# A change to a kernel

A Trainium2 kernel in raw Bass. Each change is traced through the code before it is run; then its result is given, and at the end why.

## The inputs

From the reference program:

~~~python
kernel_name = 'mk_adaln_ffn_d2_seqx_r4_6e4a70'
~~~

The reference program's inputs, by name, type and shape:

~~~text
x: float32 [64, 64, 256]
cond_512: float32 [64, 128]
L0_cond_weight: float32 [256, 256]
L0_cond_bias: float32 [256]
L0_cond_affine_w: float32 [256, 128]
L0_cond_affine_b: float32 [256]
L0_ffn_w1: float32 [1024, 256]
L0_ffn_conv_w: float32 [1024, 1, 3]
L0_ffn_conv_b: float32 [1024]
L0_ffn_w2: float32 [256, 1024]
L1_cond_W_dec: float32 [128, 7710]
L1_cond_b_dec: float32 [7710]
L1_cond_V: float32 [30, 256]
L1_ffn_W_fc: float32 [1024, 256]
L1_ffn_ln_w: float32 [1024]
L1_ffn_ln_b: float32 [1024]
L1_ffn_W_proj: float32 [256, 1024]
~~~

## The kernel

This version passes the check below. Parts that the changes do not touch are left out, as marked.

~~~python
from contextlib import ExitStack
import concourse.bass as bass
from concourse import mybir
F32 = mybir.dt.float32
F32R = mybir.dt.float32r
BF16 = mybir.dt.bfloat16
ALU = mybir.AluOpType
ACT = mybir.ActivationFunctionType
AX_X = mybir.AxisListType.X
P = 128
ROUND = 12582912.0
def adaln_ffn_program(
    nc: bass.Bass,
    x: bass.AP,
    x_t: bass.AP,
    cond_t: bass.AP,
    style_w: bass.AP,
    style_b: bass.AP,
    mod_w: bass.AP,
    mod_bias: bass.AP,
    w1_t: bass.AP,
    conv_w: bass.AP,
# ... lines 23 to 34 left out
):
    TOKENS, C = x.shape
    BATCHES = cond_t.shape[1]
    SEQ = TOKENS // BATCHES
    HID = w1_t.shape[2]
    RANK = dec_b.shape[2]
    CK = C // P
    HC = HID // P
    GT = 512
    GROUPS = TOKENS // GT
    GB = GT // SEQ
    TT = GT // P
    KP = 32
    WN = HID * C
    UNITS = CK * KP // 8
    GAIN = float(P) ** -0.5
    POOL_MUL = 4
    DVE_MUL = HC - POOL_MUL
    FIRST_LOOP = 2
    LAST_LOOP = GROUPS - 2
    with ExitStack() as ctx:
        def sb(name, shape, dt=F32):
            return ctx.enter_context(nc.sbuf_tensor(name, shape, dt))
        def pb(name, shape):
            return ctx.enter_context(nc.psum_tensor(name, shape, F32))
        def sem(name):
            return ctx.enter_context(nc.semaphore(name))
# ... lines 62 to 72 left out
        w2q = sb("w2q", [P, HC, C], BF16)
# ... lines 74 to 112 left out
        square = sb("square", [P, 4, GT])
# ... lines 114 to 153 left out
        demod_ready = sem("demod_ready")
# ... lines 155 to 163 left out
        xq_lo_ready = sem("xq_lo_ready")
# ... lines 165 to 173 left out
        scale_ready = sem("scale_ready")
# ... lines 175 to 180 left out
        x1t_psum = sem("x1t_psum")
        x1t_ready = sem("x1t_ready")
        u_taken = sem("u_taken")
        z_psum = sem("z_psum")
        z_high = sem("z_high")
        z_split = sem("z_split")
        f_psum = sem("f_psum")
        gelu_done = sem("gelu_done")
        square_done = sem("square_done")
        square_added = sem("square_added")
        proj_psum = sem("proj_psum")
        ln_step = sem("ln_step")
        rstd_ready = sem("rstd_ready")
        def wait_past(eng, s, n):
            if not isinstance(n, int) or n > 0:
                eng.wait_ge(s, n)
        def num(g):
            j, s = g
            return s if isinstance(j, int) and j == 0 else 2 * j + s
        def half_of(g):
            j, s = g
            return s // 2 if isinstance(j, int) and j == 0 else j + s // 2
        def schedule(eng, step):
            for i in range(-1, FIRST_LOOP):
                step(0, i)
            with eng.Fori(FIRST_LOOP // 2, LAST_LOOP // 2) as j:
                step(j, 0)
                step(j, 1)
            for i in range(LAST_LOOP, GROUPS + 2):
                step(0, i)
        def stages(j, s):
            def at(d):
                if isinstance(j, int) and not 0 <= s + d < GROUPS:
                    return None
                return (j, s + d)
            return at(2), at(1), at(0), at(-1), at(-2)
        block = ctx.enter_context(nc.Block())
        @block.sync
        def _(sp):
# ... lines 220 to 226 left out
            sp.dma_start(raw["w1"], w1_t.rearrange("p a b -> p (a b)")).then_inc(ld_w["w1"], 16)
            sp.dma_start(raw["w2"], w2_t.rearrange("p a b -> p (a b)")).then_inc(ld_w["w2"], 16)
            sp.dma_start(convw_s[:, :, :], conv_w).then_inc(ld_conv, 16)
            sp.dma_start(convb_s[:, :], conv_b).then_inc(ld_conv, 16)
            sp.dma_start(xt_in[:, 1, :, :], x_t[:, :, GT:2 * GT]).then_inc(ld_xt[1], 16)
            sp.dma_start(raw["fc"], fc_t.rearrange("p a b -> p (a b)")).then_inc(ld_w["fc"], 16)
            sp.dma_start(raw["proj"], proj_t.rearrange("p a b -> p (a b)")).then_inc(ld_w["proj"], 16)
            sp.dma_start(decw_s, dec_w).then_inc(ld_dec, 16)
# ... lines 235 to 256 left out
            with sp.Fori(0, GROUPS // 2 - 2) as j:
                for s in range(2):
                    load_xt((j, s + 4))
                    store((j, s))
            with sp.Fori(GROUPS // 2 - 2, GROUPS // 2) as j:
                for s in range(2):
                    store((j, s))
            sp.wait_ge(stored, 16 * GROUPS)
        @block.gpsimd
        def _(pool):
            nc.gpsimd.memset(ident[:, :], 0.0).then_inc(consts_ready, 1)
            nc.gpsimd.memset(ones[:, :], 1.0).then_inc(consts_ready, 1)
            nc.gpsimd.memset(minus_half[:, :], -0.5).then_inc(consts_ready, 1)
            nc.gpsimd.memset(u_all[:, :, :, RANK:KP], 0.0).then_inc(consts_ready, 1)
            nc.gpsimd.memset(wst[:, :, C:C + 1], 1.0).then_inc(consts_ready, 1)
            nc.gpsimd.memset(wst[:, :, C + 1:C + 2], -1.0).then_inc(consts_ready, 1)
            pool.wait_ge(consts_ready, 6)
            nc.gpsimd.affine_select(out=ident[:, :], in_=ident[:, :], compare_op=ALU.not_equal, fill=1.0,
                                    base=0, pattern=[[-1, P]], channel_multiplier=1).then_inc(consts_ready, 1)
            def modulate(g):
                n = num(g)
                pool.wait_ge(ld_xt[g[1] % 2], 16 * (half_of(g) + 1))
                pool.wait_ge(setup_dve, 2)
                wait_past(pool, y_psum, 2 * n)
                for k in range(CK):
                    nc.gpsimd.tensor_tensor(
                        xm[:, k, :].rearrange("p (b t) -> p b t", b=GB),
                        xt_in[:, g[1] % 2, k, :].rearrange("p (b t) -> p b t", b=GB),
                        style[:, k, bass.ds(n * GB, GB)].unsqueeze(2).broadcast_to([P, GB, SEQ]),
                        ALU.mult).then_inc(xm_ready, 1)
                pool.wait_ge(setup_dve, 5)
                nc.gpsimd.tensor_copy(
                    sel[:, :].rearrange("p (b t) -> p b t", b=GB),
                    ident2[:, bass.ds(n * GB, GB)].bitcast(F32).unsqueeze(2).broadcast_to([P, GB, SEQ])).then_inc(sel_ready, 1)
            def quantise_proj():
                w = raw["proj"]
                pool.wait_ge(wscale_step, 5 + 4 * 3 + 3)
                nc.gpsimd.tensor_scalar(w, w, wstat[:, 3, 2:3], ROUND, ALU.mult, ALU.add).then_inc(proj_quant, 1)
                pool.wait_ge(proj_quant, 1)
                nc.gpsimd.tensor_scalar(w, w, -ROUND, 1.0, ALU.add, ALU.mult).then_inc(proj_quant, 1)
                pool.wait_ge(proj_quant, 2)
                nc.gpsimd.tensor_scalar(w, w, 1.0, -1.0, ALU.min, ALU.max).then_inc(proj_quant, 1)
                pool.wait_ge(proj_quant, 3)
                pool.wait_ge(ld_ln, 48)
                for c in range(HC):
                    nc.gpsimd.tensor_scalar(wst[:, c, 0:C], w[:, c * C:(c + 1) * C], lnw_s[:, c:c + 1], 0.0,
                                            ALU.mult, ALU.add).then_inc(proj_quant, 1)
            def inverse_root(g, t):
                pool.wait_ge(ln_step, 3 * (TT * num(g) + t) + 3)
                nc.gpsimd.tensor_tensor(rstd[:, t:t + 1], ln_stat[:, t, 4:5], minus_half[:, :], ALU.pow)\
                  .then_inc(rstd_ready, 1)
            def add_squares(g, chunks):
                n = num(g)
                total = square_sum[:, g[1] % 2, :]
                for c in chunks:
                    pool.wait_ge(square_done, HC * n + c + 1)
                    if c == 1:
                        nc.gpsimd.tensor_tensor(total, square[:, 0, :], square[:, 1, :], ALU.add)\
                          .then_inc(square_added, 1)
                    else:
                        pool.wait_ge(square_added, (HC - 1) * n + c - 1)
                        nc.gpsimd.tensor_tensor(total, total, square[:, c % 4, :], ALU.add)\
                          .then_inc(square_added, 1)
            def keep_x1(g):
                n = num(g)
                pool.wait_ge(l1_tables, 2)
                for t in range(TT):
                    pool.wait_ge(x1_ready, TT * n + t + 1)
                    nc.gpsimd.tensor_tensor(xs[:, bass.ds(n * TT * C + t * C, C)], x1[:, t, :], lnb_proj[:, :],
                                            ALU.add).then_inc(x1_kept, 1)
            def scale_hidden(g):
                n = num(g)
                pool.wait_ge(scale_ready, n + 1)
                for c in range(DVE_MUL, HC):
                    nc.gpsimd.tensor_tensor(hid[:, c, :], hid[:, c, :], scale_b[:, :], ALU.mult).then_inc(mul_pool, 1)
            def step(j, s):
                a2, a, b, d, e = stages(j, s)
                if a2 is not None:
                    modulate(a2)
                if isinstance(j, int) and s == 0:
                    quantise_proj()
                if d is not None:
                    keep_x1(d)
                if e is not None:
                    inverse_root(e, 0)
                if b is not None:
                    scale_hidden(b)
                if e is not None:
                    inverse_root(e, 1)
                if d is not None:
                    add_squares(d, range(1, 3))
                if e is not None:
                    inverse_root(e, 2)
                if d is not None:
                    add_squares(d, range(3, HC - 2))
                if e is not None:
                    inverse_root(e, 3)
                if d is not None:
                    add_squares(d, range(HC - 2, HC))
            modulate((0, 0))
            schedule(pool, step)
        @block.scalar
        def _(act):
            act.wait_ge(setup_dve, 4)
            nc.scalar.activation(demod_b[:, 0, 0:C], demod_b[:, 1, 0:C], ACT.Sqrt).then_inc(setup_act, 1)
            def weight_sum(n, name):
                act.wait_ge(ld_w[name], 16)
                nc.scalar.activation(hq[:, 0:4, :].rearrange("p a b -> p (a b)"), raw[name], ACT.Abs,
                                     accum_out=wsum[:, n:n + 1]).then_inc(wsum_ready, 1)
                act.wait_ge(wsum_ready, n + 1)
            def centre_tap(n, c):
                act.wait_ge(h_psum, HC * n + c + 1)
                wait_past(act, hq_ready, HC // 2 * n)
                act.wait_ge(ld_conv, 32)
                nc.scalar.activation(hid[:, c, :], hbank[c % 4][:, :], ACT.Identity, bias=convb_s[:, c:c + 1],
                                     scale=convw_s[:, c, 1:2]).then_inc(tap1_done, 1)
            def silu(n, c):
                act.wait_ge(conv_done, HC * n + c + 1)
                nc.scalar.activation(hid[:, c, :], hid[:, c, :], ACT.Silu).then_inc(silu_done, 1)
            def take_demod(g, u):
                n = num(g)
                act.wait_ge(demod_psum, 2 * n + u + 1)
                wait_past(act, y_scaled, 2 * n)
                if isinstance(n, int) and n == 0:
                    act.wait_ge(setup_dve, 12)
                nc.scalar.activation(demod_b[:, u, :], gbank[0][:, :], ACT.Copy).then_inc(demod_ready, 1)
            def gelu_chunk(g, c):
                n, p = num(g), g[1] % 2
                act.wait_ge(f_psum, HC * n + c + 1)
                if c == 0:
                    act.wait_ge(l1_tables, 2)
                nc.scalar.activation(gelu[:, p, c, :], hbank[c % 4][:, :], ACT.Gelu).then_inc(gelu_done, 1)
            def square_chunk(g, c):
                n, p = num(g), g[1] % 2
                act.wait_ge(gelu_done, HC * n + c + 1)
                if c >= 4:
                    act.wait_ge(square_added, (HC - 1) * n + max(c - 4, 1))
                else:
                    wait_past(act, square_added, (HC - 1) * n)
                nc.scalar.activation(square[:, c % 4, :], gelu[:, p, c, :], ACT.Square).then_inc(square_done, 1)
            def gelus(g, chunks):
                for c in chunks:
                    gelu_chunk(g, c)
                    if c > chunks[0]:
                        square_chunk(g, c - 1)
                square_chunk(g, chunks[-1])
            def take_x1t(g):
                n = num(g)
                for k in range(CK):
                    act.wait_ge(x1t_psum, 2 * n + k + 1)
                    wait_past(act, z_psum, n)
                    nc.scalar.activation(x1_t[:, k, :], gbank[k][:, :], ACT.Copy).then_inc(x1t_ready, 1)
            def high_z(g):
                n = num(g)
                act.wait_ge(z_psum, n + 1)
                wait_past(act, f_psum, HC * n)
                nc.scalar.activation(z_parts[:, :], gbank[1][:, :], ACT.Copy).then_inc(z_high, 1)
            def take_u(g):
                n = num(g)
                act.wait_ge(u_copied, UNITS)
                wait_past(act, z_psum, n)
                for k in range(CK):
                    nc.scalar.activation(
# ... lines 420 to 422 left out
            def take_scale(g):
                n = num(g)
                act.wait_ge(scale_psum, n + 1)
                wait_past(act, hq_ready, HC // 2 * n)
                nc.scalar.activation(scale_b[:, :], gbank[0][:, :], ACT.Copy).then_inc(scale_ready, 1)
            def high_xq(g):
                n = num(g)
                for k in range(CK):
                    act.wait_ge(xqt_psum, 2 * n + k + 1)
                    wait_past(act, h_psum, HC * n)
                    nc.scalar.activation(xq_hi[:, k, :], gbank[k][:, :], ACT.Copy).then_inc(xq_hi_ready, 1)
            def step(j, s):
                _, a, b, d, e = stages(j, s)
                setup = s if isinstance(j, int) else None
                if setup == 0:
                    act.wait_ge(wquant_step, 6)
                for c in range(HC):
                    if b is not None:
                        centre_tap(num(b), c)
                        if c >= 2:
                            silu(num(b), c - 2)
                    if c in (1, 3) and a is not None:
                        take_demod(a, c // 2)
                if b is not None:
                    silu(num(b), HC - 2)
                    silu(num(b), HC - 1)
                if setup == -1:
                    weight_sum(2, "fc")
                    weight_sum(3, "proj")
                if d is not None:
                    take_x1t(d)
                    high_z(d)
                if b is not None:
                    take_scale(b)
                if d is not None:
                    gelus(d, range(0, HC // 2))
                if a is not None:
                    high_xq(a)
                if d is not None:
                    gelus(d, range(HC // 2, HC))
                if b is not None:
                    take_u(b)
            weight_sum(0, "w1")
            weight_sum(1, "w2")
            schedule(act, step)
        @block.vector
        def _(dve):
# ... lines 470 to 507 left out
            dve.wait_ge(wscale_step, 5)
            def weight_scale(n):
                done = 5 + 4 * n
                dve.wait_ge(wtotal_ready, n + 1)
                nc.vector.tensor_scalar(wstat[:, n, 0:1], pbank[n % 2][:, 0:1], 1.0 / WN, None, ALU.mult)\
                  .then_inc(wscale_step, 1)
                dve.wait_ge(wscale_step, done + 1)
                if n < 2:
                    nc.vector.tensor_scalar(wstat[:, n, 1:2], wstat[:, n, 0:1], 1e-5, None, ALU.max)\
                      .then_inc(wscale_step, 1)
                else:
                    nc.vector.tensor_scalar(wstat[:, n, 1:2], wstat[:, n, 0:1], 1e-6, None, ALU.add)\
                      .then_inc(wscale_step, 1)
                dve.wait_ge(wscale_step, done + 2)
                nc.vector.reciprocal(wstat[:, n, 2:3], wstat[:, n, 1:2]).then_inc(wscale_step, 1)
                dve.wait_ge(wscale_step, done + 3)
                nc.vector.reciprocal(wstat[:, n, 3:4], wstat[:, n, 2:3]).then_inc(wscale_step, 1)
                dve.wait_ge(wscale_step, done + 4)
            def ternary(n, name, to):
                w = raw[name]
                nc.vector.tensor_scalar(w, w, wstat[:, n, 2:3], ROUND, ALU.mult, ALU.add).then_inc(wquant_step, 1)
                dve.wait_ge(wquant_step, 3 * n + 1)
                nc.vector.tensor_scalar(w, w, -ROUND, 1.0, ALU.add, ALU.min).then_inc(wquant_step, 1)
                dve.wait_ge(wquant_step, 3 * n + 2)
                nc.vector.tensor_scalar(to, w, -1.0, None, ALU.max).then_inc(wquant_step, 1)
            def decoder_unit(unit):
                k, r = divmod(unit, KP // 8)
                r *= 8
                m = min(8, RANK - r)
                dve.wait_ge(ld_dec, 64)
                dve.wait_ge(u_ready, unit + 1)
                nc.vector.tensor_tensor(
                    u_all[:, k, :, r:r + m].rearrange("p b r -> p r b"),
                    pbank[unit % 2][:, 0:m * BATCHES].rearrange("p (r b) -> p r b", r=m),
                    decb_s[:, k, r:r + m].unsqueeze(2).broadcast_to([P, m, BATCHES]),
                    ALU.add).then_inc(u_copied, 1)
            def decoder_last():
                dve.wait_ge(u_ready, UNITS + 1)
                nc.vector.tensor_tensor(u_last, pbank[0][:, 0:P], declb_s, ALU.add).then_inc(u_last_step, 1)
                dve.wait_ge(u_last_step, 1)
                nc.vector.tensor_copy(u_last_parts[:, :], u_last).then_inc(u_last_step, 1)
                dve.wait_ge(u_last_step, 2)
                nc.vector.tensor_tensor(u_last_parts[64:128, :], u_last[64:128, :],
                                        u_last_parts[64:128, :].bitcast(F32), ALU.subtract)\
                  .then_inc(u_last_step, 1)
            def combined_weight():
                for m in range(2):
                    cols = slice(m * GT, (m + 1) * GT)
                    dve.wait_ge(g_ready, m + 1)
                    nc.vector.tensor_copy(g_parts[:, cols], pbank[m][:, :]).then_inc(wquant_step, 1)
                    dve.wait_ge(wquant_step, 9 + 3 * m + 1)
                    for q in (1, 3):
                        rows = slice(q * KP, q * KP + KP)
                        nc.vector.tensor_tensor(g_parts[rows, cols], pbank[m][rows, :],
                                                g_parts[rows, cols].bitcast(F32), ALU.subtract)\
                          .then_inc(wquant_step, 1)
            def norm_tables():
                dve.wait_ge(lnsum_ready, 1)
                nc.vector.tensor_scalar(wst_mean[:, :], pbank[0][:, 0:C], -1.0 / HID, None, ALU.mult)\
                  .then_inc(l1_tables, 1)
                nc.vector.tensor_copy(lnb_proj[:, :], pbank[0][:, C:2 * C]).then_inc(l1_tables, 1)
                dve.wait_ge(l1_tables, 1)
                nc.vector.tensor_tensor(wst[:, :, 0:C], wst[:, :, 0:C],
                                        wst_mean[:, :].unsqueeze(1).broadcast_to([P, HC, C]), ALU.add)\
                  .then_inc(pbank_free, 2)
            def demodulate(g, u):
                n = num(g)
                dve.wait_ge(y_psum, 2 * n + u + 1)
                dve.wait_ge(demod_ready, 2 * n + u + 1)
                wait_past(dve, xqt_psum, 2 * n)
                nc.vector.tensor_tensor(y[:, 2 * u:2 * u + 2, :].rearrange("p t c -> p (t c)"), gbank[1][:, :],
                                        demod_b[:, u, :], ALU.mult).then_inc(y_scaled, 1)
            def clip(g):
                n = num(g)
                dve.wait_ge(y_scaled, 2 * n + 2)
                nc.vector.tensor_scalar(y[:, :, :], y[:, :, :], 256.0, -256.0, ALU.min, ALU.max)\
                  .then_inc(y_clipped, 1)
                dve.wait_ge(y_clipped, n + 1)
                nc.vector.tensor_reduce(y_stat[:, 0, :], y[:, :, :], AX_X, ALU.max,
                                        apply_absolute_value=True).then_inc(y_maxed, 1)
            def quantise(g):
                n = num(g)
                dve.wait_ge(y_maxed, n + 1)
                nc.vector.tensor_scalar(y_stat[:, 1, :], y_stat[:, 0, :], 1e-5, None, ALU.max).then_inc(y_scale, 1)
                dve.wait_ge(y_scale, 5 * n + 1)
                nc.vector.reciprocal(y_stat[:, 2, :], y_stat[:, 1, :]).then_inc(y_scale, 1)
                dve.wait_ge(y_scale, 5 * n + 2)
                nc.vector.tensor_scalar(y_stat[:, 3, :], y_stat[:, 2, :], 127.0, None, ALU.mult).then_inc(y_scale, 1)
                dve.wait_ge(y_scale, 5 * n + 3)
                nc.vector.reciprocal(y_stat[:, 4, :], y_stat[:, 3, :]).then_inc(y_scale, 1)
                for t in range(TT):
                    nc.vector.tensor_scalar(y[:, t, :], y[:, t, :], y_stat[:, 3, t:t + 1], ROUND, ALU.mult,
                                            ALU.add).then_inc(y_rounded, 1)
                    if t == 0:
                        dve.wait_ge(y_scale, 5 * n + 4)
                        nc.vector.tensor_scalar(y_back[:, :], y_stat[:, 4, :], wstat[:, 0, 3:4], None, ALU.mult)\
                          .then_inc(y_scale, 1)
                dve.wait_ge(y_scale, 5 * n + 5)
                for t in range(TT):
                    dve.wait_ge(y_rounded, TT * n + t + 1)
                    nc.vector.tensor_scalar(y[:, t, :], y[:, t, :], -ROUND, y_back[:, t:t + 1], ALU.add,
                                            ALU.mult).then_inc(xq_ready, 1)
            def low_parts(g):
                n = num(g)
                for k in range(CK):
                    dve.wait_ge(xq_hi_ready, 2 * n + k + 1)
                    wait_past(dve, h_psum, HC * n)
                    nc.vector.tensor_tensor(xq_lo[:, k, :], gbank[k][:, :], xq_hi[:, k, :].bitcast(F32),
                                            ALU.subtract).then_inc(xq_lo_ready, 1)
            def tap0(n, c):
                dve.wait_ge(tap1_done, HC * n + c + 1)
# ... lines 619 to 629 left out
            def hidden_max(g):
                n = num(g)
                dve.wait_ge(silu_done, HC * n + HC)
                wait_past(dve, max_t_psum, n)
                nc.vector.tensor_reduce(hid_max[:, :], hid[:, :, :].rearrange("p c t -> p t c"), AX_X, ALU.max,
                                        apply_absolute_value=True).then_inc(hid_maxed, 1)
            def hidden_scale(g):
# ... lines 637 to 639 left out
                nc.vector.tensor_reduce(h_stat[:, 0, :], gbank[0][:, :].rearrange("p (t q) -> p t q", t=TT), AX_X,
                                        ALU.max).then_inc(h_scale, 1)
                dve.wait_ge(h_scale, 6 * n + 1)
                nc.vector.tensor_scalar(h_stat[:, 1, :], h_stat[:, 0, :], 1e-5, None, ALU.max).then_inc(h_scale, 1)
                dve.wait_ge(h_scale, 6 * n + 2)
                nc.vector.reciprocal(h_stat[:, 2, :], h_stat[:, 1, :]).then_inc(h_scale, 1)
# ... lines 646 to 652 left out
            def hidden_quantise(g):
                n = num(g)
                def rounded(c):
# ... lines 656 to 659 left out
                    nc.vector.tensor_scalar(hq[:, c:c + 2, :], hid[:, c:c + 2, :], ROUND, -ROUND, ALU.add, ALU.add)\
                      .then_inc(hq_ready, 1)
                dve.wait_ge(scale_ready, n + 1)
                wait_past(dve, w2_psum, 2 * n)
                for c in range(0, DVE_MUL, 2):
# ... lines 665 to 669 left out
            def residual(g, u):
                n = num(g)
                dve.wait_ge(h_scale, 6 * n + 6)
                dve.wait_ge(ld_x, 16 * GROUPS)
                for t in range(2 * u, 2 * u + 2):
                    dve.wait_ge(w2_psum, 2 * n + u + 1)
                    wait_past(dve, x1t_psum, 2 * n)
                    wait_past(dve, x1_kept, TT * n)
                    nc.vector.scalar_tensor_tensor(
                        out=x1[:, t, :], in0=gbank[t // 2][:, (t % 2) * C:(t % 2 + 1) * C], scalar=h_back[:, t:t + 1],
                        in1=xs[:, bass.ds(n * TT * C + t * C, C)], op0=ALU.mult, op1=ALU.add).then_inc(x1_ready, 1)
            def split_z(g):
                n = num(g)
                dve.wait_ge(z_high, n + 1)
                nc.vector.tensor_tensor(z_parts[64:128, :], gbank[1][64:128, :], z_parts[64:128, :].bitcast(F32),
                                        ALU.subtract).then_inc(z_split, 1)
            def ln_tile(g, t):
                n = num(g)
                at = 3 * (TT * n + t)
                dve.wait_ge(proj_psum, TT * n + t + 1)
                nc.vector.tensor_scalar(ln_stat[:, t, 0:3], pbank[t % 2][:, C:C + 3], 1.0 / HID, None, ALU.mult)\
                  .then_inc(ln_step, 1)
                dve.wait_ge(ln_step, at + 1)
                nc.vector.scalar_tensor_tensor(out=ln_stat[:, t, 3:4], in0=ln_stat[:, t, 0:1],
                                               scalar=ln_stat[:, t, 1:2], in1=ln_stat[:, t, 2:3], op0=ALU.mult,
                                               op1=ALU.add).then_inc(ln_step, 1)
                dve.wait_ge(ln_step, at + 2)
                nc.vector.tensor_scalar(ln_stat[:, t, 4:5], ln_stat[:, t, 3:4], 0.0, 1e-5, ALU.max, ALU.add)\
                  .then_inc(ln_step, 1)
            def finish_tile(g, t):
                n = num(g)
                dve.wait_ge(rstd_ready, TT * n + t + 1)
                dve.wait_ge(x1_kept, TT * n + t + 1)
                xo = xs[:, bass.ds(n * TT * C + t * C, C)]
                nc.vector.scalar_tensor_tensor(out=xo, in0=pbank[t % 2][:, 0:C], scalar=rstd[:, t:t + 1], in1=xo,
                                               op0=ALU.mult, op1=ALU.add)\
                  .then_inc(pbank_free, 1)
            def conv(g, chunks):
                n = num(g)
                for c in chunks:
# ... lines 710 to 714 left out
            def step(j, s):
                _, a, b, d, e = stages(j, s)
                setup = s if isinstance(j, int) else None
                if setup == 0:
                    weight_scale(2)
                    weight_scale(3)
                for c in range(HC):
                    if b is not None:
                        conv(b, [c])
                    if setup == 0:
                        decoder_unit(c)
                    if c in (1, 3) and a is not None:
                        demodulate(a, c // 2)
                    if c in (5, 6) and d is not None:
                        residual(d, c - 5)
                if a is not None:
                    clip(a)
                if setup == 0:
                    decoder_last()
                    ternary(2, "fc", raw["fc"])
                if b is not None:
                    hidden_max(b)
                if e is not None:
                    ln_tile(e, 0)
                    finish_tile(e, 0)
                if b is not None:
                    hidden_scale(b)
                if d is not None:
                    split_z(d)
                if e is not None:
                    ln_tile(e, 1)
                if a is not None:
                    quantise(a)
                if e is not None:
                    finish_tile(e, 1)
                if setup == 0:
                    combined_weight()
                if b is not None:
                    hidden_quantise(b)
                if setup == -1:
                    weight_scale(1)
                    ternary(1, "w2", w2q[:, :, :].rearrange("p a b -> p (a b)"))
                if e is not None:
                    ln_tile(e, 2)
                if a is not None:
                    low_parts(a)
                if setup == 0:
                    norm_tables()
                if e is not None:
                    finish_tile(e, 2)
                    ln_tile(e, 3)
                    finish_tile(e, 3)
            weight_scale(0)
            ternary(0, "w1", w1q[:, :, :].rearrange("p a b -> p (a b)"))
            schedule(dve, step)
        @block.tensor
        def _(pe):
# ... lines 772 to 784 left out
            mm.then_inc(setup_pe, 1)
            def weight_total(n):
                pe.wait_ge(wsum_ready, n + 1)
                pe.wait_ge(consts_ready, 7)
                if n >= 2:
                    pe.wait_ge(wscale_step, 5 + 4 * (n - 2) + 1)
                nc.tensor.matmul(pbank[n % 2][:, 0:1], ones[:, :], wsum[:, n:n + 1], start=True, stop=True)\
                  .then_inc(wtotal_ready, 1)
            def decoder_unit(unit):
                k, r = divmod(unit, KP // 8)
                r *= 8
                pe.wait_ge(ld_dec, 64)
                if unit < 2:
                    pe.wait_ge(wscale_step, 5 + 4 * (2 + unit) + 1)
                else:
                    pe.wait_ge(u_copied, unit - 1)
                for q in range(min(8, RANK - r)):
                    mm = nc.tensor.matmul(pbank[unit % 2][:, q * BATCHES:(q + 1) * BATCHES],
                                          decw_s[:, r + q, k * P:(k + 1) * P], cond_s[:, 0:BATCHES],
                                          start=True, stop=True)
                mm.then_inc(u_ready, 1)
            def decoder_last():
                pe.wait_ge(u_copied, UNITS - 1)
                nc.tensor.matmul(pbank[0][:, 0:P], cond_s[:, :], declw_s, start=True, stop=True)\
                  .then_inc(u_ready, 1)
            def combined_weight():
                pe.wait_ge(ld_ln, 48)
                pe.wait_ge(wquant_step, 9)
                pe.wait_ge(u_copied, UNITS)
                pe.wait_ge(u_last_step, 1)
                w = raw["fc"].rearrange("p (k n) -> p k n", k=CK)
                for m in range(2):
                    for k in range(CK):
                        mm = nc.tensor.matmul(pbank[m][:, :], v_s[:, k, :], w[:, k, m * GT:(m + 1) * GT],
                                              start=(k == 0), stop=(k == CK - 1))
                    mm.then_inc(g_ready, 1)
            def norm_tables():
                pe.wait_ge(wquant_step, 15)
                pe.wait_ge(proj_quant, 3 + HC)
                for c in range(HC):
                    nc.tensor.matmul(pbank[0][:, 0:C], ones[:, :], wst[:, c, 0:C], start=(c == 0), stop=(c == HC - 1))
                for c in range(HC):
                    mm = nc.tensor.matmul(pbank[0][:, C:2 * C], lnb_s[:, c:c + 1].broadcast_to([P, P]),
                                          raw["proj"][:, c * C:(c + 1) * C], start=(c == 0), stop=(c == HC - 1))
                mm.then_inc(lnsum_ready, 1)
            def modulated(g, u):
                n = num(g)
                pe.wait_ge(sel_ready, n + 1)
                if isinstance(n, int) and n == 0:
                    pe.wait_ge(setup_dve, 12)
                if u == 0:
                    wait_past(pe, xq_lo_ready, 2 * n)
                else:
                    pe.wait_ge(demod_ready, 2 * n + 1)
                for h in range(2):
                    t = 2 * u + h
                    pick = sel[:, t * P:(t + 1) * P]
                    mm = nc.tensor.matmul(gbank[0][:, h * C:(h + 1) * C], pick, demod_parts[:, :],
                                          start=True, stop=True)
                mm.then_inc(demod_psum, 1)
                pe.wait_ge(xm_ready, CK * n + CK)
                if u == 1:
                    pe.wait_ge(y_scaled, 2 * n + 1)
                for h in range(2):
                    t = 2 * u + h
                    pick = sel[:, t * P:(t + 1) * P]
                    o = gbank[1][:, h * C:(h + 1) * C]
                    for k in range(CK):
                        nc.tensor.matmul(o, xm[:, k, t * P:(t + 1) * P], modw_s[:, k, :], start=(k == 0),
                                         stop=False)
                    mm = nc.tensor.matmul(o, pick, bias_parts[:, :], start=False, stop=True)
                mm.then_inc(y_psum, 1)
            def transpose_xq(g):
                n = num(g)
                pe.wait_ge(xq_ready, TT * n + TT)
                for k in range(CK):
                    if k == 0:
                        wait_past(pe, demod_ready, 2 * n + 2)
                        wait_past(pe, scale_ready, n)
                    else:
                        pe.wait_ge(y_scaled, 2 * n + 2)
                        wait_past(pe, z_split, n - 1)
                    for t in range(TT):
                        mm = nc.tensor.transpose(gbank[k][:, t * P:(t + 1) * P], y[:, t, k * P:(k + 1) * P],
                                                 ident[:, :])
                    mm.then_inc(xqt_psum, 1)
            def hidden(g, c, after_gelu):
                n = num(g)
                if c == 0:
                    pe.wait_ge(xq_lo_ready, 2 * n + 2)
                    if isinstance(n, int) and n == 0:
                        pe.wait_ge(wquant_step, 3)
# ... lines 877 to 884 left out
                    mm = nc.tensor.matmul(hbank[c % 4][:, :], w1q[:, k, c * P:(c + 1) * P], q[:, k, :],
                                          start=(m == 0), stop=(m == len(parts) - 1))
                mm.then_inc(h_psum, 1)
            def transpose_max(g):
                n = num(g)
                pe.wait_ge(hid_maxed, n + 1)
                wait_past(pe, x1t_ready, 2 * n)
                if isinstance(n, int) and n == 0:
                    pe.wait_ge(demod_ready, 4)
                for t in range(TT):
                    mm = nc.tensor.transpose(gbank[0][:, t * P:(t + 1) * P], hid_max[:, t * P:(t + 1) * P],
                                             ident[:, :])
                mm.then_inc(max_t_psum, 1)
            def spread_scale(g):
                n = num(g)
# ... lines 900 to 904 left out
            def second(g, u):
                n = num(g)
                if u == 0:
                    if isinstance(n, int) and n == 0:
                        pe.wait_ge(wquant_step, 6)
                    pe.wait_ge(hq_ready, HC // 2 * (n + 1))
                if not isinstance(n, int) or n + 2 < GROUPS:
                    pe.wait_ge(y_scaled if u else demod_ready, 2 * (n + 2) + 2)
                elif n + 1 < GROUPS:
                    pe.wait_ge(xq_lo_ready, 2 * (n + 1) + 2)
                else:
                    pe.wait_ge(z_split if u else scale_ready, n if u else n + 1)
                for h in range(2):
                    t = 2 * u + h
                    for c in range(HC):
                        mm = nc.tensor.matmul(gbank[u][:, h * C:(h + 1) * C], hq[:, c, t * P:(t + 1) * P],
                                              w2q[:, c, :], start=(c == 0), stop=(c == HC - 1))
                mm.then_inc(w2_psum, 1)
            def transpose_x1(g):
# ... lines 924 to 930 left out
            def low_rank(g):
                n = num(g)
                pe.wait_ge(x1t_ready, 2 * n + 2)
                pe.wait_ge(u_taken, 2 * n + 2)
                if isinstance(n, int) and n == 0:
# ... lines 936 to 945 left out
                mm.then_inc(z_psum, 1)
            def fc(g, chunks, after_conv):
                n = num(g)
                if isinstance(n, int) and n == 0:
                    pe.wait_ge(wquant_step, 15)
                for c in chunks:
                    if c == 0:
                        pe.wait_ge(z_split, n + 1)
                    if c >= 4:
                        pe.wait_ge(gelu_done, HC * n + c - 3)
                    elif after_conv:
                        pe.wait_ge(conv_done, HC * (n + 1) + c + 5)
                    else:
                        wait_past(pe, gelu_done, HC * (n - 1) + c + 5)
                        wait_past(pe, conv_done, HC * n + c + 5)
                    nc.tensor.matmul(hbank[c % 4][:, :], g_parts[:, c * P:(c + 1) * P], z_parts[:, :], start=True,
                                     stop=True).then_inc(f_psum, 1)
            def project(g, t, chunks):
                n, p = num(g), g[1] % 2
                pj = pbank[t % 2]
                for c in chunks:
                    if c == 0:
                        pe.wait_ge(gelu_done, HC * n + HC)
                        pe.wait_ge(pbank_free, TT * n + t + 1)
                    nc.tensor.matmul(pj[:, 0:C + 2], gelu[:, p, c, t * P:(t + 1) * P], wst[:, c, :],
                                     start=(c == 0), stop=(c == HC - 1))
                if HC - 1 in chunks:
                    pe.wait_ge(square_added, (HC - 1) * n + HC - 1)
                    nc.tensor.matmul(pj[:, C + 2:C + 3], square_sum[:, p, t * P:(t + 1) * P], ones[:, 0:1], start=True,
                                     stop=True).then_inc(proj_psum, 1)
            def step(j, s):
                _, a, b, d, e = stages(j, s)
                setup = s if isinstance(j, int) else None
                place = [0]
                def fill(n):
                    if e is not None:
                        for m in range(place[0], place[0] + n):
                            project(e, m // HC, [m % HC])
                    place[0] += n
                for c in range(HC):
                    if b is not None:
                        hidden(b, c, not isinstance(j, int) or s >= 2)
                    if setup == 0:
                        decoder_unit(c)
                    if c in (1, 3) and a is not None:
                        modulated(a, c // 2)
                    if c in (4, 5) and d is not None:
                        second(d, c - 4)
                fill(5)
                if d is not None:
                    transpose_x1(d)
                fill(4)
                if setup == 0:
                    decoder_last()
                if d is not None:
                    low_rank(d)
                fill(2)
                if b is not None:
                    transpose_max(b)
                fill(4)
                if b is not None:
                    spread_scale(b)
                for c in range(4):
                    if d is not None:
                        fc(d, [c], b is not None)
                    fill(2)
                if setup == 0:
                    combined_weight()
                if a is not None:
                    transpose_xq(a)
                if setup == 0:
                    norm_tables()
                if setup == -1:
                    weight_total(2)
                    weight_total(3)
                for c in range(4, HC):
                    if d is not None:
                        fc(d, [c], b is not None)
                    fill(2)
                fill(TT * HC - place[0])
            weight_total(0)
            weight_total(1)
            schedule(pe, step)
def _layout(i):
    import numpy as np
# ... lines 1031 to 1039 left out
    def quarters(a):
# ... lines 1041 to 1043 left out
        return np.ascontiguousarray(np.tile(padded, (1,) * (a.ndim - 1) + (4,)))
# ... lines 1045 to 1068 left out
def kernel(**inputs):
# ... lines 1070 to 1075 left out
    for name, a in _layout(inputs).items():
        arrays[f"in_{name}"] = a
        args[name] = nc.dram_tensor(f"in_{name}", a.shape, _mybir.dt.from_np(a.dtype), kind="ExternalInput").ap()
    shape = _np.asarray(inputs["x"]).shape
    args["out"] = nc.dram_tensor("out", (shape[0] * shape[1], shape[2]), F32, kind="ExternalOutput").ap()
# ... lines 1081 to 1084 left out
~~~

## The check

Each version is built for the chip and then run in the instruction-level simulator with its race detector on. The run must end, and the outputs must be finite and agree with the reference within bounds. A version can fail by a data race, a semaphore race, a deadlock, NaN or inf, wrong values, a read of memory that it has not written, or a refusal by the build. The simulator fills memory that was never written with NaN and refuses most reads of bytes that still belong to an earlier tile. The race detector takes semaphore waits and drains, with what follows from them, as order. Queue order serves between TensorE's matmuls and transposes, except in the row-tile case below; on another engine it does not order a compute instruction's write after an earlier compute instruction's read, whatever the distance. It also counts as data races, when nothing orders them, two engines on one PSUM bank and 32-partition quadrant, reads included; two matmuls from different row tiles of one tiling mode into one bank and quadrant; and two Pool instructions in which different Q7 cores both read or both write the same 16 partitions, the cores being counted from each operand's start partition. A wait on an engine's compute instruction covers its earlier compute instructions. Most reads of SBUF or PSUM bytes last written under another tensor's name are refused, padding included.

## Change 1, to the kernel above

~~~diff
--- before.py
+++ after.py
@@ -187,7 +187,7 @@
         f_psum = sem("f_psum")
         gelu_done = sem("gelu_done")
         square_done = sem("square_done")
-        square_added = sem("square_added")
+        square_used = sem("square_used")
         proj_psum = sem("proj_psum")
         ln_step = sem("ln_step")
         rstd_ready = sem("rstd_ready")
@@ -267,6 +267,7 @@
             nc.gpsimd.memset(ident[:, :], 0.0).then_inc(consts_ready, 1)
             nc.gpsimd.memset(ones[:, :], 1.0).then_inc(consts_ready, 1)
             nc.gpsimd.memset(minus_half[:, :], -0.5).then_inc(consts_ready, 1)
+            nc.gpsimd.memset(square[:, :, 0:1], 0.0).then_inc(square_used, 4)
             nc.gpsimd.memset(u_all[:, :, :, RANK:KP], 0.0).then_inc(consts_ready, 1)
             nc.gpsimd.memset(wst[:, :, C:C + 1], 1.0).then_inc(consts_ready, 1)
             nc.gpsimd.memset(wst[:, :, C + 1:C + 2], -1.0).then_inc(consts_ready, 1)
@@ -312,11 +313,11 @@
                     pool.wait_ge(square_done, HC * n + c + 1)
                     if c == 1:
                         nc.gpsimd.tensor_tensor(total, square[:, 0, :], square[:, 1, :], ALU.add)\
-                          .then_inc(square_added, 1)
+                          .then_inc(square_used, 2)
                     else:
-                        pool.wait_ge(square_added, (HC - 1) * n + c - 1)
+                        pool.wait_ge(square_used, 4 + HC * n + c)
                         nc.gpsimd.tensor_tensor(total, total, square[:, c % 4, :], ALU.add)\
-                          .then_inc(square_added, 1)
+                          .then_inc(square_used, 1)
             def keep_x1(g):
                 n = num(g)
                 pool.wait_ge(l1_tables, 2)
@@ -331,10 +332,14 @@
                     nc.gpsimd.tensor_tensor(hid[:, c, :], hid[:, c, :], scale_b[:, :], ALU.mult).then_inc(mul_pool, 1)
             def step(j, s):
                 a2, a, b, d, e = stages(j, s)
+                if e is not None:
+                    add_squares(e, range(1, 5))
                 if a2 is not None:
                     modulate(a2)
                 if isinstance(j, int) and s == 0:
                     quantise_proj()
+                if e is not None:
+                    add_squares(e, range(5, HC))
                 if d is not None:
                     keep_x1(d)
                 if e is not None:
@@ -342,17 +347,8 @@
                 if b is not None:
                     scale_hidden(b)
                 if e is not None:
-                    inverse_root(e, 1)
-                if d is not None:
-                    add_squares(d, range(1, 3))
-                if e is not None:
-                    inverse_root(e, 2)
-                if d is not None:
-                    add_squares(d, range(3, HC - 2))
-                if e is not None:
-                    inverse_root(e, 3)
-                if d is not None:
-                    add_squares(d, range(HC - 2, HC))
+                    for t in range(1, TT):
+                        inverse_root(e, t)
             modulate((0, 0))
             schedule(pool, step)
         @block.scalar
@@ -389,17 +385,8 @@
             def square_chunk(g, c):
                 n, p = num(g), g[1] % 2
                 act.wait_ge(gelu_done, HC * n + c + 1)
-                if c >= 4:
-                    act.wait_ge(square_added, (HC - 1) * n + max(c - 4, 1))
-                else:
-                    wait_past(act, square_added, (HC - 1) * n)
+                act.wait_ge(square_used, HC * n + c + 1)
                 nc.scalar.activation(square[:, c % 4, :], gelu[:, p, c, :], ACT.Square).then_inc(square_done, 1)
-            def gelus(g, chunks):
-                for c in chunks:
-                    gelu_chunk(g, c)
-                    if c > chunks[0]:
-                        square_chunk(g, c - 1)
-                square_chunk(g, chunks[-1])
             def take_x1t(g):
                 n = num(g)
                 for k in range(CK):
@@ -439,10 +426,12 @@
                 for c in range(HC):
                     if b is not None:
                         centre_tap(num(b), c)
-                        if c >= 2:
-                            silu(num(b), c - 2)
-                    if c in (1, 3) and a is not None:
-                        take_demod(a, c // 2)
+                    if e is not None:
+                        square_chunk(e, c)
+                    if b is not None and c >= 2:
+                        silu(num(b), c - 2)
+                    if c in (2, 4) and a is not None:
+                        take_demod(a, c // 2 - 1)
                 if b is not None:
                     silu(num(b), HC - 2)
                     silu(num(b), HC - 1)
@@ -452,14 +441,13 @@
                 if d is not None:
                     take_x1t(d)
                     high_z(d)
+                if a is not None:
+                    high_xq(a)
                 if b is not None:
                     take_scale(b)
                 if d is not None:
-                    gelus(d, range(0, HC // 2))
-                if a is not None:
-                    high_xq(a)
-                if d is not None:
-                    gelus(d, range(HC // 2, HC))
+                    for c in range(HC):
+                        gelu_chunk(d, c)
                 if b is not None:
                     take_u(b)
             weight_sum(0, "w1")
@@ -723,45 +711,46 @@
                         conv(b, [c])
                     if setup == 0:
                         decoder_unit(c)
-                    if c in (1, 3) and a is not None:
-                        demodulate(a, c // 2)
+                    if c in (2, 4) and a is not None:
+                        demodulate(a, c // 2 - 1)
+                    if c == 5 and a is not None:
+                        clip(a)
                     if c in (5, 6) and d is not None:
                         residual(d, c - 5)
                 if a is not None:
-                    clip(a)
+                    quantise(a)
+                if setup == -1:
+                    weight_scale(1)
+                    ternary(1, "w2", w2q[:, :, :].rearrange("p a b -> p (a b)"))
                 if setup == 0:
                     decoder_last()
                     ternary(2, "fc", raw["fc"])
+                if e is not None:
+                    ln_tile(e, 0)
                 if b is not None:
                     hidden_max(b)
                 if e is not None:
-                    ln_tile(e, 0)
                     finish_tile(e, 0)
+                if d is not None:
+                    split_z(d)
+                if a is not None:
+                    low_parts(a)
                 if b is not None:
                     hidden_scale(b)
-                if d is not None:
-                    split_z(d)
                 if e is not None:
                     ln_tile(e, 1)
-                if a is not None:
-                    quantise(a)
+                if setup == 0:
+                    combined_weight()
                 if e is not None:
                     finish_tile(e, 1)
-                if setup == 0:
-                    combined_weight()
                 if b is not None:
                     hidden_quantise(b)
-                if setup == -1:
-                    weight_scale(1)
-                    ternary(1, "w2", w2q[:, :, :].rearrange("p a b -> p (a b)"))
                 if e is not None:
                     ln_tile(e, 2)
-                if a is not None:
-                    low_parts(a)
+                    finish_tile(e, 2)
                 if setup == 0:
                     norm_tables()
                 if e is not None:
-                    finish_tile(e, 2)
                     ln_tile(e, 3)
                     finish_tile(e, 3)
             weight_scale(0)
@@ -833,7 +822,7 @@
                 if isinstance(n, int) and n == 0:
                     pe.wait_ge(setup_dve, 12)
                 if u == 0:
-                    wait_past(pe, xq_lo_ready, 2 * n)
+                    wait_past(pe, scale_ready, n)
                 else:
                     pe.wait_ge(demod_ready, 2 * n + 1)
                 for h in range(2):
@@ -843,7 +832,9 @@
                                           start=True, stop=True)
                 mm.then_inc(demod_psum, 1)
                 pe.wait_ge(xm_ready, CK * n + CK)
-                if u == 1:
+                if u == 0:
+                    wait_past(pe, xq_lo_ready, 2 * n)
+                else:
                     pe.wait_ge(y_scaled, 2 * n + 1)
                 for h in range(2):
                     t = 2 * u + h
@@ -859,8 +850,8 @@
                 pe.wait_ge(xq_ready, TT * n + TT)
                 for k in range(CK):
                     if k == 0:
-                        wait_past(pe, demod_ready, 2 * n + 2)
-                        wait_past(pe, scale_ready, n)
+                        pe.wait_ge(demod_ready, 2 * n + 2)
+                        wait_past(pe, x1t_ready, 2 * (n - 1))
                     else:
                         pe.wait_ge(y_scaled, 2 * n + 2)
                         wait_past(pe, z_split, n - 1)
@@ -888,9 +879,10 @@
             def transpose_max(g):
                 n = num(g)
                 pe.wait_ge(hid_maxed, n + 1)
-                wait_past(pe, x1t_ready, 2 * n)
-                if isinstance(n, int) and n == 0:
-                    pe.wait_ge(demod_ready, 4)
+                if not isinstance(n, int) or n + 1 < GROUPS:
+                    pe.wait_ge(xq_lo_ready, 2 * (n + 1) + 2)
+                else:
+                    pe.wait_ge(x1t_ready, 2 * n)
                 for t in range(TT):
                     mm = nc.tensor.transpose(gbank[0][:, t * P:(t + 1) * P], hid_max[:, t * P:(t + 1) * P],
                                              ident[:, :])
@@ -910,10 +902,12 @@
                     pe.wait_ge(hq_ready, HC // 2 * (n + 1))
                 if not isinstance(n, int) or n + 2 < GROUPS:
                     pe.wait_ge(y_scaled if u else demod_ready, 2 * (n + 2) + 2)
+                elif u == 0:
+                    pe.wait_ge(scale_ready, n + 1)
                 elif n + 1 < GROUPS:
                     pe.wait_ge(xq_lo_ready, 2 * (n + 1) + 2)
                 else:
-                    pe.wait_ge(z_split if u else scale_ready, n if u else n + 1)
+                    pe.wait_ge(z_split, n)
                 for h in range(2):
                     t = 2 * u + h
                     for c in range(HC):
@@ -970,7 +964,7 @@
                     nc.tensor.matmul(pj[:, 0:C + 2], gelu[:, p, c, t * P:(t + 1) * P], wst[:, c, :],
                                      start=(c == 0), stop=(c == HC - 1))
                 if HC - 1 in chunks:
-                    pe.wait_ge(square_added, (HC - 1) * n + HC - 1)
+                    pe.wait_ge(square_used, 4 + HC * n + HC)
                     nc.tensor.matmul(pj[:, C + 2:C + 3], square_sum[:, p, t * P:(t + 1) * P], ones[:, 0:1], start=True,
                                      stop=True).then_inc(proj_psum, 1)
             def step(j, s):
@@ -987,11 +981,11 @@
                         hidden(b, c, not isinstance(j, int) or s >= 2)
                     if setup == 0:
                         decoder_unit(c)
-                    if c in (1, 3) and a is not None:
-                        modulated(a, c // 2)
-                    if c in (4, 5) and d is not None:
-                        second(d, c - 4)
-                fill(5)
+                    if c in (2, 4) and a is not None:
+                        modulated(a, c // 2 - 1)
+                    if c in (5, 6) and d is not None:
+                        second(d, c - 5)
+                fill(4)
                 if d is not None:
                     transpose_x1(d)
                 fill(4)
@@ -999,29 +993,26 @@
                     decoder_last()
                 if d is not None:
                     low_rank(d)
+                fill(3)
+                if a is not None:
+                    transpose_xq(a)
+                if setup == -1:
+                    weight_total(2)
+                    weight_total(3)
                 fill(2)
                 if b is not None:
                     transpose_max(b)
-                fill(4)
+                fill(3)
                 if b is not None:
                     spread_scale(b)
-                for c in range(4):
+                if setup == 0:
+                    combined_weight()
+                for c in range(HC):
                     if d is not None:
                         fc(d, [c], b is not None)
                     fill(2)
                 if setup == 0:
-                    combined_weight()
-                if a is not None:
-                    transpose_xq(a)
-                if setup == 0:
                     norm_tables()
-                if setup == -1:
-                    weight_total(2)
-                    weight_total(3)
-                for c in range(4, HC):
-                    if d is not None:
-                        fc(d, [c], b is not None)
-                    fill(2)
                 fill(TT * HC - place[0])
             weight_total(0)
             weight_total(1)
~~~

### Trace

1. The diff, hunk by hunk.
   - Semaphore `square_added` becomes `square_used`.
   - Pool adds a memset of `square[:, :, 0:1]` with an increment of 4.
   - `add_squares` increments by 2 at c=1 and by 1 after that, and its wait becomes `4 + HC * n + c`.
   - Pool `step` runs `add_squares` on e instead of d, in two pieces, and `inverse_root` 1 to 3 move together.
   - `square_chunk` waits on `square_used`; `gelus` goes.
   - ACT `step`: squares of e go into the chunk loop, `take_demod` moves to c 2 and 4, `high_xq` comes before `take_scale`, and the gelus form one run.
   - DVE `step`: demodulate, clip, quantise, weight_scale(1), split_z, low_parts and combined_weight move.
   - `modulated`: the gbank[0] wait becomes `scale_ready, n`, and the `xq_lo_ready` wait moves to the gbank[1] half.
   - `transpose_xq`, `transpose_max` and `second` get new gbank waits.
   - `project` waits on `square_used`.
   - PE `step`: modulated at c 2 and 4, second at 5 and 6, transpose_xq before transpose_max, all fc chunks after spread_scale.

2. Constants. `UNITS = CK * KP // 8`, and g_parts has two halves of GT=512, so HID=1024 and HC=8. From `demod_b[:, 0, 0:C]` and two C columns per 512-wide bank, C=256 and CK=2. GROUPS is `TOKENS // GT`, which is 4096 // 512 = 8 for these inputs.

3. Does `square_used` count correctly? The memset gives 4. Group n adds 2 at c=1 and 1 for each of c=2..7, which is 8. After chunk c the value is 4+8n+c+1. The Pool wait for c=2, n=0 is 6, which is 4+2. For c=7 it is 11, reached after c=6. Group 1, c=2: 14 = 12+2. ACT chunk c=4, n=0 waits 5, met by the c=1 add (6), which has read slot 0. For c=0, n=1 it waits 9, the value after chunk 4 of group 0 (4+4+1). PE waits 4+8n+8, the group's total. All increments come from Pool, so the count has one source.

4. Does the memset race with ACT's first Square? `act.wait_ge(square_used, HC * n + c + 1)` is 1 for the first chunk, so the memset has completed. The `consts_ready` count stays at 6 and then 7. Whether another view shares the bytes of `square` lies in lines left out, and nothing is concluded from that.

5. Does `total` get overwritten while PE still reads it? Group n's adds run in step n+2. Pool's step n+1 ended with `inverse_root(n-1, 3)`, whose `ln_step` wait follows `proj_psum` of group n-1, hence PE's reads of group n-2 with the same parity. Closed.

6. Step -1: a=0, the rest None. PE: modulated(0,0) has `wait_past(pe, scale_ready, 0)`, skipped as n=0; `xq_lo_ready` 0 is skipped too. modulated(0,1) waits demod_ready 1 and y_scaled 1, which ACT and DVE supply at their c=2. transpose_xq(0) waits xq_ready 4, demod_ready 2 and y_scaled 2; `2 * (n - 1)` is -2 and is skipped. DVE runs clip at c=5, then quantise(0), which needs nothing further from PE. weight_total(2) waits wsum_ready 3 and wscale_step 6. ACT's weight sums need only loads. DVE's low_parts(0) then gets xq_hi_ready from high_xq(0). This step finishes.

7. Step 0: a=1, b=0, d and e None. PE issues hidden(0,0..2) with decoder units, then at c=2 modulated(a, 0). `num((0, 1))` is 1. The new line `wait_past(pe, scale_ready, n)` becomes `pe.wait_ge(scale_ready, 1)`. Who supplies that 1?
   - The printed increment is `nc.scalar.activation(scale_b[:, :], gbank[0][:, :], ACT.Copy).then_inc(scale_ready, 1)` in take_scale.
   - take_scale(0) runs in ACT's step 0 and waits `act.wait_ge(scale_psum, n + 1)`, which is 1.
   - The scale matmul comes from spread_scale(0), which the new PE step places after the chunk loop, after transpose_xq and transpose_max.
   
   PE is therefore parked before the instruction that would lead to the increment. The body of spread_scale is left out, but it is PE work behind this wait whatever it holds.

8. Could ACT reach take_scale without spread_scale(0)? No earlier step calls it: in step -1, b is None. ACT in step 0 also stops sooner, at `take_demod` (c=2), `act.wait_ge(demod_psum, 2 * n + u + 1)` = 3, because PE has issued only two demod results. The cycle holds on either path.

9. Is the index convention read correctly? After step i, take_scale(b) leaves scale_ready at i+1. In step i, modulated has n=i+1 and asks for i+1, one step too many. In `second`, group n=i-1 asks for `scale_ready, n + 1` = i, which is available on entry to step i. The old transpose_xq asked for n, but it stood after spread_scale in the same step. Moved ahead of it, the same number cannot be met. A middle trip, i=4, n=5, asks for 5 when only 4 exist.

10. Remaining gbank waits, briefly. transpose_xq k=0 at step i waits x1t_ready 2i, after take_x1t of group i-1, and k=1 waits z_split i: both are issued earlier in the step. transpose_max waits xq_lo_ready 2(i+1)+2, met by low_parts(a), which DVE places before hidden_scale(b). `second` u=0 waits demod_ready 2(n+2)+2, the just-issued modulated pair. These close; none of them releases step 7.

11. Does anything fail before step 0, c=2? Step -1 showed ordered gbank use. hidden(0,0..3) writes separate hbanks, read by centre_tap after h_psum. No printed line gives an earlier race.

12. Weighing. The `scale_ready` wait in modulated(1, 0) is certain on every schedule and is met at the first group with n=1. The recount of `square_used` is sound. The forecast is a hang: PE waits for ACT's scale copy, and ACT waits for PE work queued behind that very wait.

Verdict before the run: it deadlocks (chance of passing: 2 in 100).

### Result

The version deadlocked.

~~~text
DeadlockException: Deadlock detected!
simulate(): machine quiescent with 11 timeline(s) still parked — deadlock:
  Core 0: ACT waits for PE, PE waits for ACT.
  The program has branches, so an instruction said to be still to come may never run.
  Core 0: ACT is stuck at I-771 (EventSemaphore, just before kernel.py:378): demod_psum (Sem131) is 2 and must be >= 3. PE I-3052 (Matmult, kernel.py:831) would add 1, but comes 1 instruction after I-3051, where PE is stuck; 9 more instructions would add to it.
  Core 0: PE is stuck at I-3051 (Matmult, kernel.py:831): scale_ready (Sem152) is 0 and must be >= 1. ACT I-812 (Activation, kernel.py:414) would add 1, but comes 25 instructions after I-771, where ACT is stuck; 5 more instructions would add to it.
  Core 0: PL is stuck at I-231 (EventSemaphore, just before kernel.py:283): ld_xt0 (Sem109) is 16 and must be >= 32. SP I-83 (DMACopy, kernel.py:248) would add 16, but comes 8 instructions after I-74, where SP is stuck; 1 more instruction would add to it.
  Core 0: SP is stuck at I-74 (DMACopy, kernel.py:243): u_ready (Sem121) is 3 and must be >= 8. PE I-3072 (Matmult, kernel.py:791) would add 1, but comes 19 instructions after I-3051, where PE is stuck; 5 
~~~

## Trying a fix

Steps 7 and 9 found it: PE at I-3051 wants `scale_ready` 1 and has 0, while ACT at I-771 wants `demod_psum` 3 and has 2. The repair must ask `modulated` for the previous step's scale copy, `n - 1`.

~~~diff
--- before.py
+++ after.py
@@ -823,5 +823,5 @@
                     pe.wait_ge(setup_dve, 12)
                 if u == 0:
-                    wait_past(pe, scale_ready, n)
+                    wait_past(pe, scale_ready, n - 1)
                 else:
                     pe.wait_ge(demod_ready, 2 * n + 1)
~~~

From n=2 on, the wait names the scale copy that last read `gbank[0]`, issued a step earlier. At n=1 it is skipped, but `hidden(0, 0)` has already waited `xq_lo_ready` 2, which covers the `low_parts` read of that bank. Later waits on `square_used`, `xq_lo_ready` and `pbank_free` recount without a cycle. The left-out bodies of `spread_scale` and `transpose_x1`, and steps never yet reached, remain the risk; a pass is likely. Chance of passing: 86 in 100.

The patched version passed the check.

The run confirms that asking for the previous step's scale copy ends the hang and that the check finds no second fault in the change behind it; the patched version was not run on a chip. The patch cures the fault: from n=2 on the wait still covers the last reader of `gbank[0]`, and it now asks only for a copy of an earlier step, which needs no PE work behind the wait. It gives up nothing of the change. The other moved waits passed together; no run tested one alone.

## Why change 1 failed

The deciding rule comes from the code: an in-order engine cannot wait for a result that needs its own later work. Before the change, `modulated` waited for `xq_lo_ready` at `2 * n`, which covered the last reader of `gbank[0]`, `low_parts`. The wait on `scale_ready` at n stood in `transpose_xq`, after `spread_scale` in the same step; the change asks for the same count in `modulated`, ahead of it.

The same semaphore cycle would hang a chip: the Trainium skill's page on debugging hangs lists unsatisfiable waits as a cause.

The trace in hindsight. The forecast was right. Step 7 decided it, step 8 named ACT's stop, and the patched version bears out step 9's arithmetic. Step 6 is wrong that in step -1 all but a are None: `at(2)` gives Pool group 1 as a2, so it runs `modulate` on it; this does not touch the verdict. Step 4 left open whether other names share the bytes of `square`, and step 11 rests on `hidden`, which is printed only in part. The patched version keeps the `square_used` scheme and the other moved waits; its pass agrees, in the simulator, with what steps 3, 5 and 10 concluded, though no run tested them one by one.

To carry over. When stages are reordered inside a software pipeline and a wait moves to another place in the step, recompute its count, for the first group and for a middle one, from the last access that it has to cover at that place, and check that the increment does not depend on work the waiting engine issues later.
